# A change to a kernel

A Trainium2 kernel in Tile. Each change is traced through the code before it is run; then its result is given, and at the end why.

## The inputs

From the reference program:

~~~python
kernel_name = 'mk_conv_attn_hybrid_d2_conv_nchw384_56c14c'
~~~

The reference program's inputs, by name, type and shape:

~~~text
x: float32 [8, 384, 32, 32]
L0_conv_norm_w: float32 [384]
L0_conv_in_proj_w: float32 [768, 384]
L0_conv_conv1d_w: float32 [384, 4]
L0_conv_conv1d_b: float32 [384]
L0_conv_x_proj_w: float32 [56, 384]
L0_conv_dt_proj_w: float32 [384, 24]
L0_conv_dt_proj_b: float32 [384]
L0_conv_A_log: float32 [384, 16]
L0_conv_D_param: float32 [384]
L0_conv_out_proj_w: float32 [384, 384]
L0_conv_scale_mod: float32 [1]
L0_conv_dw_w: float32 [384, 3, 3]
L0_conv_dw_b: float32 [384]
L0_conv_res_scale: float32 [1]
L1_attn_Wqkv: float32 [384, 1152]
L1_attn_Wproj: float32 [384, 384]
L1_attn_bproj: float32 [384]
L1_ffn_W1: float32 [1536, 384]
L1_ffn_b1: float32 [1536]
L1_ffn_W2: float32 [384, 1536]
L1_ffn_b2: float32 [384]
~~~

## The kernel

This version passes the check below.

~~~python
from contextlib import ExitStack
import concourse.bass as bass
import concourse.tile as tile
from concourse import mybir
from concourse._compat import with_exitstack
from concourse.masks import make_causal_mask, make_identity
F32 = mybir.dt.float32
BF16 = mybir.dt.bfloat16
AF = mybir.ActivationFunctionType
ALU = mybir.AluOpType
AX = mybir.AxisListType
PSUM = bass.MemoryType.PSUM
DRAM = bass.MemoryType.DRAM
P = 128
B, C, H, W = 8, 384, 32, 32
L = H * W
NC = C // P
HB = 512
NH = L // HB
NT = L // P
NS = 16
RANK = 24
DCONV = 4
HEADS = 6
HD = C // HEADS
FF = 4 * C
NF = FF // P
GROUPS = 5
QMAX = 128.0
QEPS = 1e-5
QCLIP = QMAX - QEPS
FFN_B = GROUPS * (B // GROUPS)
QT = HB // P
MASKED = -1e30
BC0 = 32
DW = BC0 + 2 * NS
PARTS = ((0, 0), (0, 1), (1, 1), (1, 0))
AHEAD = 2
ORDER = (0, 1, 2, 3, 5, 6, 4, 7)
LOG_EXP = "natural_log_exp_and_others"
V_NORM, V_CW, V_CB, V_DTB, V_D, V_DW, V_DWB, V_BP, V_B2, V_ALOG = 0, 1, 5, 6, 7, 8, 17, 18, 19, 20
NV = V_ALOG + NS
@with_exitstack
def kernel_body(
    ctx: ExitStack,
    tc: tile.TileContext,
    x: bass.AP,
    vecs: bass.AP,
    b1: bass.AP,
    scales: bass.AP,
    w_in: bass.AP,
    w_x: bass.AP,
    w_dt: bass.AP,
    w_out: bass.AP,
    w_qkv: bass.AP,
    w_proj: bass.AP,
    w1: bass.AP,
    w2: bass.AP,
    out: bass.AP,
):
    nc = tc.nc
    pin = tc.keep_in_program_order
    const = ctx.enter_context(tc.tile_pool(name="const", bufs=1))
    small = ctx.enter_context(tc.tile_pool(name="small", bufs=4))
    big = ctx.enter_context(tc.tile_pool(name="big", bufs=6))
    mid = ctx.enter_context(tc.tile_pool(name="mid", bufs=12))
    ptp = ctx.enter_context(tc.tile_pool(name="ptp", bufs=2))
    sp = ctx.enter_context(tc.tile_pool(name="scan", bufs=2))
    dram = ctx.enter_context(tc.tile_pool(name="dram", bufs=3, space=DRAM))
    ps = ctx.enter_context(tc.tile_pool(name="ps", bufs=1, space=PSUM))
    def ctile(name, shape, dt=F32):
        return const.tile(shape, dt, name=name, tag=name)
    def btile(name):
        return big.tile([P, NC, L], F32, name=name, tag="big")
    def mtile(name, n=L):
        return mid.tile([P, n], F32, name=name, tag="mid")
    BANKS = {"y": 1, "da": 2, "s": 2, "pt": 2, "av": 1}
    turn = [0]
    def bank(name, tag=None):
        if tag is None:
            turn[0] += 1
            tag = ("s", "pt")[turn[0] % 2]
        return ps.tile([P, HB], F32, name=name, tag=tag, bufs=BANKS[tag])
    def half(h):
        return slice(h * HB, (h + 1) * HB)
    def chunk(c):
        return slice(c * P, (c + 1) * P)
    def load(dst, src):
        nc.sync.dma_start(out=dst, in_=src)
    def weights(name, src):
        w = btile(name).rearrange("p c l -> p (c l)")[:, : NC * 2 * C]
        w = w.rearrange("p (c e) -> p c e", e=2 * C)
        load(w, src.rearrange("(c p) e -> p c e", p=P))
        return w
    spilled = {}
    def spill(key, src, name):
        d = dram.tile([P, L], F32, name=name, tag="sp_" + "_".join(str(k) for k in key[1:]))
        nc.sync.dma_start(out=d, in_=src)
        spilled[key] = d
    nc.scalar.preload_act_table_set(LOG_EXP)
    vec = ctile("vec", [P, NC, NV])
    nc.scalar.dma_start(out=vec, in_=vecs.rearrange("(c p) v -> p c v", p=P))
    wx = ctile("wx", [P, NC, DW])
    nc.vector.memset(wx, 0.0)
    nc.scalar.dma_start(out=wx[:, :, :RANK], in_=w_x[:, :RANK].rearrange("(c p) e -> p c e", p=P))
    nc.scalar.dma_start(out=wx[:, :, BC0:], in_=w_x[:, RANK:].rearrange("(c p) e -> p c e", p=P))
    wdt = ctile("wdt", [P, C])
    for d in range(2):
        nc.scalar.dma_start(out=wdt[d * DW : d * DW + RANK, :], in_=w_dt)
        nc.scalar.dma_start(
            out=wdt[d * DW + RANK : d * DW + RANK + 1, :],
            in_=vecs[:, V_DTB : V_DTB + 1].rearrange("c o -> o c"),
        )
    sc = ctile("sc", [P, 2])
    nc.scalar.dma_start(out=sc, in_=scales.to_broadcast([P, 2]))
    b1t = ctile("b1t", [P, NF])
    nc.scalar.dma_start(out=b1t, in_=b1)
    wout = ctile("wout", [P, NC, C])
    nc.scalar.dma_start(out=wout, in_=w_out.rearrange("(c p) e -> p c e", p=P))
    wv = ctile("wv", [P, NC, C])
    nc.scalar.dma_start(out=wv, in_=w_qkv[:, 2 * C :].rearrange("(c p) e -> p c e", p=P))
    wproj = ctile("wproj", [P, NC, C])
    nc.scalar.dma_start(out=wproj, in_=w_proj.rearrange("(c p) e -> p c e", p=P))
    ident = ctile("ident", [P, P])
    make_identity(nc, ident)
    identb = ctile("identb", [P, P], BF16)
    nc.vector.tensor_copy(identb, ident)
    cmask = mtile("cmask", P)
    make_causal_mask(nc, cmask, mask_val=MASKED)
    cmaskb = ctile("cmaskb", [P, P], BF16)
    nc.vector.tensor_copy(cmaskb, cmask)
    onesc = ctile("onesc", [P, P])
    nc.gpsimd.memset(onesc, 1.0 / C)
    onecol = ctile("onecol", [P, 1])
    nc.gpsimd.memset(onecol, 1.0)
    eps = ctile("eps", [P, 2])
    nc.gpsimd.memset(eps[:, 0:1], 1e-6)
    nc.gpsimd.memset(eps[:, 1:2], 1e-5)
    onerow = ctile("onerow", [P, 1])
    nc.vector.tensor_tensor(
        onerow, ident[:, RANK : RANK + 1], ident[:, DW + RANK : DW + RANK + 1], ALU.add
    )
    amat = ctile("amat", [P, NC, NS])
    nc.scalar.activation(amat, vec[:, :, V_ALOG : V_ALOG + NS], AF.Exp)
    nc.vector.tensor_scalar(amat, amat, -1.0, None, ALU.mult)
    diagd = ctile("diagd", [P, NC, P])
    for c in range(NC):
        nc.vector.tensor_scalar(diagd[:, c, :], ident, vec[:, c, V_D : V_D + 1], None, ALU.mult)
    rssm = ctile("rssm", [P, 1])
    nc.vector.tensor_tensor(rssm, sc[:, 0:1], sc[:, 1:2], ALU.mult)
    rsh = ctile("rsh", [P, 1])
    nc.vector.tensor_scalar(rsh, sc[:, 1:2], 0.5, None, ALU.mult)
    dwbh = ctile("dwbh", [P, NC])
    nc.vector.tensor_scalar(dwbh, vec[:, :, V_DWB], 0.5, None, ALU.mult)
    w1s = dram.tile([C, FF], F32, name="w1s", tag="w1s", bufs=1)
    w2s = dram.tile([FF, C], F32, name="w2s", tag="w2s", bufs=1)
    def binarize(src, dst, nk, nout, per, name, emit):
        gs = nout // GROUPS
        st = {}
        def part(w, k, n):
            return w[k * P : (k + n) * P, :].rearrange("(k p) e -> p k e", p=P)
        def view(k, n):
            t = btile(f"{name}_{k}")
            v = t.rearrange("p c l -> p (c l)")[:, : n * nout].rearrange("p (k e) -> p k e", k=n)
            load(v, part(src, k, n))
            return v
        starts = list(range(0, nk, per))
        @emit
        def _():
            st["ones"] = small.tile([P, P], F32, name=f"ones_{name}", tag="bones", bufs=1)
            nc.vector.memset(st["ones"], 1.0 / (gs * nk * P))
            st["mps"] = bank(f"mps_{name}", "av")
        for k in starts:
            @emit
            def _(k=k, n=min(per, nk - k)):
                v = view(k, n)
                sums = small.tile([P, GROUPS], F32, name=f"sums_{name}_{k}", tag="bsums", bufs=1)
                for g in range(GROUPS):
                    nc.vector.tensor_reduce(
                        sums[:, g : g + 1], v[:, :, g * gs : (g + 1) * gs], AX.XY, ALU.add
                    )
                nc.tensor.matmul(
                    out=st["mps"][:, :GROUPS],
                    lhsT=st["ones"],
                    rhs=sums,
                    start=(k == 0),
                    stop=(k == starts[-1]),
                )
        @emit
        def _():
            st["mean"] = small.tile([P, GROUPS], F32, name=f"mean_{name}", tag="bmean", bufs=1)
            nc.vector.tensor_copy(st["mean"], st["mps"][:, :GROUPS])
        for k in starts:
            @emit
            def _(k=k, n=min(per, nk - k)):
                v = view(k, n)
                for g in range(GROUPS):
                    z = v[:, :, g * gs : (g + 1) * gs]
                    nc.vector.tensor_scalar(z, z, st["mean"][:, g : g + 1], None, ALU.subtract)
                t = btile(f"sg_{name}_{k}")
                sg = t.rearrange("p c l -> p (c l)")[:, : n * nout].rearrange("p (k e) -> p k e", k=n)
                z, sg = v[:, :, : GROUPS * gs], sg[:, :, : GROUPS * gs]
                nc.scalar.activation(sg, z, AF.Sign)
                nc.vector.tensor_tensor(sg, sg, z, ALU.subtract)
                nc.vector.tensor_tensor(z, z, sg, ALU.add)
                nc.vector.memset(v[:, :, GROUPS * gs :], 0.0)
                nc.sync.dma_start(out=part(dst, k, n), in_=v)
    def mean_of(c_of, name):
        m = bank(name)
        for c in range(NC):
            nc.tensor.matmul(out=m, lhsT=onesc, rhs=c_of(c), start=(c == 0), stop=(c == NC - 1))
        return m
    def rstd_of(v, e):
        nc.scalar.activation(v, v, AF.Ln, bias=eps[:, e : e + 1])
        nc.scalar.activation(v, v, AF.Exp, scale=-0.5)
    def squares(src, h, name):
        sqs = []
        for c in range(NC):
            if c % 2 == 0:
                sq = mtile(f"sq_{name}_{h}_{c}").rearrange("p (i l) -> p i l", i=2)
            nc.scalar.activation(sq[:, c % 2, :], src[:, c, half(h)], AF.Square)
            sqs.append(sq[:, c % 2, :])
        return sqs
    def layernorm(src, name, emit):
        dst = src
        st = {}
        for h in range(NH):
            @emit
            def _(h=h):
                mean = mean_of(lambda c: src()[:, c, half(h)], f"mean_{name}_{h}")
                for c in range(NC):
                    nc.vector.tensor_tensor(
                        dst()[:, c, half(h)], src()[:, c, half(h)], mean, ALU.subtract
                    )
                st[h] = squares(dst(), h, name)
        for h in range(NH):
            @emit
            def _(h=h):
                var = mean_of(lambda c: st[h][c], f"var_{name}_{h}")
                rstd_of(var, 1)
                for c in range(NC):
                    nc.vector.tensor_tensor(
                        dst()[:, c, half(h)], dst()[:, c, half(h)], var, ALU.mult
                    )
    def before_scan(b, emit):
        st = {}
        @emit
        def _():
            st["xn"] = btile(f"xn_{b}")
            load(st["xn"], x[b].rearrange("(c p) l -> p c l", p=P))
            st["xd"] = mtile(f"xd_{b}")
        for h in range(NH):
            @emit
            def _(h=h):
                sqs = squares(st["xn"], h, f"n0_{b}")
                ms = mean_of(lambda c: sqs[c], f"ms_{b}_{h}")
                rstd_of(ms, 0)
                for c in range(NC):
                    xc = st["xn"][:, c, half(h)]
                    nc.vector.scalar_tensor_tensor(
                        xc, xc, vec[:, c, V_NORM : V_NORM + 1], ms, ALU.mult, ALU.mult
                    )
        def in_proj(c, i, h):
            mp = bank(f"in_{b}_{c}_{i}_{h}", "av")
            for k in range(NC):
                nc.tensor.matmul(
                    out=mp,
                    lhsT=st["win", c][:, k, i, :],
                    rhs=st["xn"][:, k, half(h)],
                    start=(k == 0),
                    stop=(k == NC - 1),
                )
            nc.scalar.copy(st["up" if i == 0 else "z", c][:, half(h)], mp)
        def conv(c, d, h):
            acc = bank(f"u{d}_{b}_{c}_{h}", "pt")
            up = st["up", c]
            for s in range(DCONV):
                w = vec[:, c, V_CW + DCONV - 1 - s : V_CW + DCONV - s]
                if s == 0:
                    nc.scalar.activation(acc, up[:, half(h)], AF.Copy, scale=w)
                    continue
                lo, hi = h * HB, (h + 1) * HB
                if d == 0:
                    t0, t1 = max(lo, s), hi
                    tap = up[:, t0 - s : t1 - s]
                else:
                    t0, t1 = lo, min(hi, L - s)
                    tap = up[:, t0 + s : t1 + s]
                to = acc[:, t0 - lo : t1 - lo]
                nc.vector.scalar_tensor_tensor(to, tap, w, to, ALU.mult, ALU.add)
            nc.scalar.activation(
                st["u", d, c][:, half(h)], acc, AF.Identity, bias=vec[:, c, V_CB : V_CB + 1]
            )
        def local(c, h):
            acc = bank(f"loc_{b}_{c}_{h}", "pt")
            r0, rows = h * (HB // W), HB // W
            img = acc.rearrange("p (i j) -> p i j", j=W)
            src = st["xn"][:, c, :].rearrange("p (i j) -> p i j", j=W)
            nc.scalar.activation(
                acc, st["xn"][:, c, half(h)], AF.Copy, scale=vec[:, c, V_DW + 4 : V_DW + 5]
            )
            for k in range(9):
                di, dj = k // 3 - 1, k % 3 - 1
                if k == 4:
                    continue
                i0, i1 = max(r0, -di), min(r0 + rows, H - di)
                j0, j1 = max(0, -dj), W - max(0, dj)
                to = img[:, i0 - r0 : i1 - r0, j0:j1]
                nc.vector.scalar_tensor_tensor(
                    to,
                    src[:, i0 + di : i1 + di, j0 + dj : j1 + dj],
                    vec[:, c, V_DW + k : V_DW + k + 1],
                    to,
                    ALU.mult,
                    ALU.add,
                )
            return acc
        for c in range(NC):
            @emit
            def _(c=c):
                w = mtile(f"win_{b}_{c}", NC * 2 * P).rearrange("p (k i e) -> p k i e", k=NC, i=2)
                for i in range(2):
                    load(
                        w[:, :, i, :],
                        w_in[:, i * C + c * P : i * C + (c + 1) * P].rearrange("(k p) e -> p k e", p=P),
                    )
                st["win", c] = w
                st["up", c] = mtile(f"up_{b}_{c}")
                st["z", c] = mtile(f"z_{b}_{c}")
                for d in range(2):
                    st["u", d, c] = mtile(f"u{d}_{b}_{c}")
            for i in range(2):
                for h in range(NH):
                    emit(lambda c=c, i=i, h=h: in_proj(c, i, h), 2.6)
            for d in range(2):
                for h in range(NH):
                    emit(lambda c=c, d=d, h=h: conv(c, d, h), 3.0)
            def gates(c=c):
                st["xc"] = mtile(f"xc_{b}_{c}")
                load(st["xc"], x[b, chunk(c), :])
                accs = [local(c, h) for h in range(NH)]
                with tc.high_priority(offset=60):
                    for t in (st["u", 0, c], st["u", 1, c], st["z", c]):
                        pin(nc.scalar.activation(t, t, AF.Silu))
                    for h in range(NH):
                        pin(
                            nc.scalar.activation(
                                accs[h], accs[h], AF.Tanh, scale=0.5, bias=dwbh[:, c : c + 1]
                            )
                        )
                    pin(nc.scalar.preload_act_table_set(LOG_EXP))
                for h in range(NH):
                    acc, xc = accs[h], st["xc"][:, half(h)]
                    nc.vector.scalar_tensor_tensor(
                        acc, acc, 1.0, st["xn"][:, c, half(h)], ALU.add, ALU.mult
                    )
                    nc.vector.scalar_tensor_tensor(xc, acc, rsh, xc, ALU.mult, ALU.add)
                spill((b, "t", c), st["xc"], f"st_{b}_{c}")
                spill((b, "z", c), st["z", c], f"sz_{b}_{c}")
                usum = mtile(f"us_{b}_{c}")
                nc.vector.tensor_tensor(usum, st["u", 0, c], st["u", 1, c], ALU.add)
                spill((b, "us", c), usum, f"sus_{b}_{c}")
                for d in range(2):
                    spill((b, "u", d, c), st["u", d, c], f"su_{d}_{b}_{c}")
            emit(gates, 14.0)
            for h in range(NH):
                def project(c=c, h=h):
                    xp = bank(f"xp_{b}_{c}_{h}", "pt")
                    for d in range(2):
                        nc.tensor.matmul(
                            out=xp[d * DW : (d + 1) * DW, :],
                            lhsT=wx[:, c, :],
                            rhs=st["u", d, c][:, half(h)],
                            start=True,
                            stop=True,
                        )
                    xd = st["xd"][:, half(h)]
                    if c == 0:
                        nc.scalar.activation(xd, xp, AF.Identity, bias=onerow)
                    else:
                        nc.vector.tensor_tensor(xd, xd, xp, ALU.add)
                emit(project)
        @emit
        def _():
            for d in range(2):
                rows = dram.tile([2 * NS, L], F32, name=f"rows{d}_{b}", tag=f"rows{d}")
                nc.sync.dma_start(out=rows, in_=st["xd"][d * DW + BC0 : (d + 1) * DW, :])
                spilled[b, "rows", d] = rows
        def delta(c, d, h):
            ew = mtile(f"ew{d}_{b}_{c}_{h}").rearrange("p (i l) -> p i l", i=2)
            du = mtile(f"du{d}_{b}_{c}_{h}").rearrange("p (i l) -> p i l", i=2)
            e, w, dl, u = ew[:, 0, :], ew[:, 1, :], du[:, 0, :], du[:, 1, :]
            load(u, spilled[b, "u", d, c][:, half(h)])
            dp = bank(f"dp{d}_{b}_{c}_{h}", "pt")
            r = slice(d * DW, d * DW + RANK + 1)
            nc.tensor.matmul(
                out=dp, lhsT=wdt[r, chunk(c)], rhs=st["xd"][r, half(h)], start=True, stop=True
            )
            nc.scalar.activation(e, dp, AF.Abs)
            nc.scalar.activation(e, e, AF.Exp, scale=-1.0)
            nc.scalar.activation(w, e, AF.Identity, bias=onecol)
            nc.scalar.activation(dl, w, AF.Ln)
            nc.vector.scalar_tensor_tensor(dl, dp, 0.0, dl, ALU.max, ALU.add)
            nc.vector.scalar_tensor_tensor(dp, w, 1.0, e, ALU.subtract, ALU.subtract)
            nc.vector.tensor_tensor(dl, dl, dp, ALU.subtract)
            nc.vector.tensor_tensor(u, u, dl, ALU.mult)
            for i, what in enumerate(("dl", "ud")):
                t = dram.tile([P, HB], F32, name=f"s{what}_{d}_{b}_{c}_{h}", tag=f"sp_{what}_{d}_{c}_{h}")
                nc.sync.dma_start(out=t, in_=du[:, i, :])
                spilled[b, what, d, c, h] = t
        for c in range(NC):
            for d, h in PARTS:
                emit(lambda c=c, d=d, h=h: delta(c, d, h), 3.0)
    class Unit:
        def __init__(self, b, c, part, n):
            self.b, self.c, self.part, self.n = b, c, part, n
            self.d, self.h = PARTS[part]
            self.name = f"{b}_{c}_{part}_{n}"
    units = [
        Unit(b, c, part, n)
        for b in ORDER
        for c in range(NC)
        for part in range(len(PARTS))
        for n in range(0, NS, 2)
    ]
    sst = {}
    def s_load(u):
        if u.n == 0:
            for what in ("ud", "dl"):
                t = sp.tile([P, HB], F32, name=f"{what}_{u.name}", tag=what)
                load(t, spilled[u.b, what, u.d, u.c, u.h])
                sst[what, u.b, u.c, u.part] = t
        for i in range(2):
            r = sp.tile([P, 2, HB], F32, name=f"bc{i}_{u.name}", tag=f"bc{i}", bufs=3 + i)
            rows = spilled[u.b, "rows", u.d][i * NS + u.n : i * NS + u.n + 2, half(u.h)]
            load(r, rows.partition_broadcast(P))
            sst["bc", i, u.name] = r
    def s_first(u):
        g = sp.tile([P, 2, HB], F32, name=f"g_{u.name}", tag="g", bufs=7)
        ud = sst["ud", u.b, u.c, u.part].unsqueeze(1).to_broadcast([P, 2, HB])
        pin(nc.gpsimd.tensor_tensor(g, ud, sst.pop(("bc", 0, u.name)), ALU.mult))
        sst["g", u.name] = g
    def s_scan(u):
        g = sst["g", u.name]
        key = ("carry", u.b, u.c, u.d)
        begins = u.part % 2 == 0
        if begins and u.n == 0:
            sst[key] = sp.tile([P, NS], F32, name=f"carry_{u.name}", tag="carry")
        carry = sst[key]
        for i in range(2):
            n = u.n + i
            da = bank(f"da_{u.name}_{i}", "da")
            nc.scalar.activation(
                da, sst["dl", u.b, u.c, u.part], AF.Exp, scale=amat[:, u.c, n : n + 1]
            )
            first = 0.0 if begins else carry[:, n : n + 1]
            gi, step = g[:, i, :], -1 if u.d else 1
            nc.vector.tensor_tensor_scan(
                gi[:, ::step], da[:, ::step], gi[:, ::step], first, ALU.mult, ALU.add
            )
        if begins:
            end = 0 if u.d else HB - 1
            pin(nc.gpsimd.tensor_copy(carry[:, u.n : u.n + 2], g[:, :, end]))
        pin(nc.gpsimd.tensor_tensor(g, g, sst.pop(("bc", 1, u.name)), ALU.mult))
    def s_sum(u):
        opens = u.part != 2 and u.n == 0
        closes = u.part != 1 and u.n == NS - 2
        if opens:
            sst["y"] = bank(f"y_{u.name}", "y").rearrange("p (j k) -> p j k", k=P)
        y, g = sst["y"], sst.pop(("g", u.name))
        for i in range(2):
            for j in range(QT):
                nc.tensor.matmul(
                    out=y[:, j, :],
                    lhsT=g[:, i, chunk(j)],
                    rhs=ident,
                    is_transpose=True,
                    start=(opens and i == 0 and j == 0),
                    stop=(closes and i == 1),
                    skip_group_check=True,
                )
        if closes:
            yt = sp.tile([P, QT, P], F32, name=f"yt_{u.name}", tag="yt")
            nc.scalar.copy(yt, y)
            sst["yt", u.part] = yt
    def s_gate(u):
        if u.n != NS - 2 or u.part < 2:
            return
        b, c, h = u.b, u.c, u.h
        yts = [sst["yt", 2]] if h == 1 else [sst["yt", 0], sst["yt", 3]]
        both = []
        for what in ("us", "z"):
            t = sp.tile([P, HB], F32, name=f"{what}h_{u.name}", tag=what, bufs=1)
            load(t, spilled[b, what, c][:, half(h)])
            both.append(t)
        us, sz = both
        tp = bank(f"yb_{u.name}")
        nc.tensor.matmul(
            out=tp, lhsT=diagd[:, c, :], rhs=us, start=True, stop=False, skip_group_check=True
        )
        for yt in yts:
            for i in range(QT):
                nc.tensor.matmul(
                    out=tp[:, chunk(i)],
                    lhsT=yt[:, i, :],
                    rhs=ident,
                    is_transpose=True,
                    start=False,
                    stop=(yt is yts[-1] and i == QT - 1),
                    skip_group_check=True,
                )
        gy = sp.tile([P, HB], F32, name=f"gy_{u.name}", tag="gy", bufs=1)
        nc.vector.tensor_tensor(gy, sz, tp, ALU.mult)
        t = dram.tile([P, HB], F32, name=f"sgy_{u.name}", tag=f"sp_gy_{c}_{h}")
        nc.sync.dma_start(out=t, in_=gy)
        spilled[b, "gy", c, h] = t
    def attention(b, emit_ffn, emit):
        st = {}
        @emit
        def _():
            st["t"] = btile(f"t_{b}")
            st["gy"] = btile(f"gy_{b}")
            for h in range(NH):
                for c in range(NC):
                    load(st["gy"][:, c, half(h)], spilled[b, "gy", c, h])
            for c in range(NC):
                load(st["t"][:, c, :], spilled[b, "t", c])
        for h in range(NH):
            for m in range(NC):
                @emit
                def _(m=m, h=h):
                    op = bank(f"op_{b}_{m}_{h}")
                    for c in range(NC):
                        nc.tensor.matmul(
                            out=op,
                            lhsT=wout[:, c, chunk(m)],
                            rhs=st["gy"][:, c, half(h)],
                            start=(c == 0),
                            stop=(c == NC - 1),
                        )
                    to = st["t"][:, m, half(h)]
                    nc.vector.scalar_tensor_tensor(to, op, rssm, to, ALU.mult, ALU.add)
        @emit
        def _():
            for m in range(NC):
                spill((b, "t1", m), st["t"][:, m, :], f"st1_{b}_{m}")
            st["xn"] = st["t"]
            st["wqk"] = weights(f"wqk_{b}", w_qkv[:, : 2 * C])
        layernorm(lambda: st["t"], f"na_{b}", emit)
        for s in range(2):
            for m in range(NC):
                for h in range(NH):
                    @emit
                    def _(s=s, m=m, h=h):
                        if m == 0 and h == 0:
                            st["qk"[s]] = btile(f"{'qk'[s]}_{b}")
                        qp = bank(f"qp_{b}_{s}_{m}_{h}")
                        for c in range(NC):
                            o = s * C + m * P
                            nc.tensor.matmul(
                                out=qp,
                                lhsT=st["wqk"][:, c, o : o + P],
                                rhs=st["xn"][:, c, half(h)],
                                start=(c == 0),
                                stop=(c == NC - 1),
                            )
                        nc.any.tensor_copy(st["qk"[s]][:, m, half(h)], qp)
        for j in range(NT):
            @emit
            def _(j=j):
                if j == 0:
                    st["v"] = btile(f"v_{b}").rearrange("p c l -> p (c l)").rearrange(
                        "p (j e) -> p j e", e=C
                    )
                vp = bank(f"vp_{b}_{j}")
                for c in range(NC):
                    nc.tensor.matmul(
                        out=vp[:, :C],
                        lhsT=st["xn"][:, c, chunk(j)],
                        rhs=wv[:, c, :],
                        start=(c == 0),
                        stop=(c == NC - 1),
                    )
                nc.any.tensor_copy(st["v"][:, j, :], vp[:, :C])
        @emit
        def _():
            st["o"] = btile(f"o_{b}")
        def rows_of(e):
            return slice(e * HD, (e + 1) * HD)
        def blocks_of(n):
            return [(k0, min(k0 + HB, n)) for k0 in range(0, n, HB)]
        def probabilities(c, g, steps):
            nb = g + 1
            def scores(i, qi, n, kb, k0, k1):
                if kb == 0:
                    for e in range(2):
                        st["pr", c, g, i, e] = mtile(f"pr_{b}_{c}_{qi}_{e}")
                    if i == 0:
                        for what in ("nm", "rs"):
                            st[what, c, g] = small.tile(
                                [P, QT, 2, nb], F32, name=f"{what}_{b}_{c}_{g}", tag=f"{what}{nb}"
                            )
                nm, rs = st["nm", c, g], st["rs", c, g]
                ss = [bank(f"s_{b}_{c}_{qi}_{kb}_{e}", "s") for e in range(2)]
                for e in range(2):
                    nc.tensor.matmul(
                        out=ss[e][:, : k1 - k0],
                        lhsT=st["q"][rows_of(e), c, chunk(qi)],
                        rhs=st["k"][rows_of(e), c, k0:k1],
                        start=True,
                        stop=(k1 < n),
                    )
                if k1 == n:
                    for e in range(2):
                        nc.tensor.matmul(
                            out=ss[e][:, k1 - k0 - P : k1 - k0],
                            lhsT=identb,
                            rhs=cmaskb,
                            start=False,
                            stop=True,
                        )
                for e in range(2):
                    s = ss[e][:, : k1 - k0]
                    pr = st["pr", c, g, i, e][:, k0:k1]
                    m = nm[:, i, e, kb : kb + 1]
                    nc.vector.tensor_reduce(m, s, AX.X, ALU.max, negate=True)
                    nc.scalar.activation(
                        pr, s, AF.Exp, bias=m, accum_out=rs[:, i, e, kb : kb + 1]
                    )
            for i in range(QT):
                qi = g * QT + i
                n = (qi + 1) * P
                for kb, (k0, k1) in enumerate(blocks_of(n)):
                    steps(lambda i=i, qi=qi, n=n, kb=kb, k0=k0, k1=k1: scores(i, qi, n, kb, k0, k1))
        def weighted_values(c, g, steps):
            last = (g + 1) * QT - 1
            def factors():
                nm, rs = st["nm", c, g], st["rs", c, g]
                if g == 0:
                    nc.vector.reciprocal(rs, rs)
                    return
                low = small.tile([P, QT, 2, 1], F32, name=f"low_{b}_{c}", tag="low")
                nc.vector.tensor_reduce(low, nm, AX.X, ALU.min)
                nc.vector.tensor_tensor(nm, low.to_broadcast([P, QT, 2, 2]), nm, ALU.subtract)
                nc.scalar.activation(nm, nm, AF.Exp)
                nc.vector.tensor_tensor(rs, rs, nm, ALU.mult)
                nc.vector.tensor_reduce(low, rs, AX.X, ALU.add)
                nc.vector.reciprocal(low, low)
                nc.vector.tensor_tensor(rs, nm, low.to_broadcast([P, QT, 2, 2]), ALU.mult)
            def scaled(i, kb):
                n = (g * QT + i + 1) * P
                k0, k1 = blocks_of(n)[kb]
                for e in range(2):
                    pr = st["pr", c, g, i, e][:, k0:k1]
                    f = st["rs", c, g][:, i, e, kb : kb + 1]
                    nc.scalar.activation(pr, pr, AF.Copy, scale=f)
            def turned(j):
                cols = slice(max(j - g * QT, 0) * P, HB)
                for e in range(2):
                    pt = bank(f"pt_{b}_{c}_{g}_{j}_{e}", "pt")
                    for i in range(max(j - g * QT, 0), QT):
                        nc.tensor.transpose(
                            pt[:, chunk(i)], st["pr", c, g, i, e][:, chunk(j)], ident
                        )
                    ptn = ptp.tile([P, HB], F32, name=f"ptn_{b}_{c}_{g}_{j}_{e}", tag=f"ptn{e}")
                    nc.scalar.copy(ptn[:, cols], pt[:, cols])
                    st["ptn", j, e] = ptn
            def weigh(j):
                if j == 0:
                    st["av"] = bank(f"av_{b}_{c}_{g}", "av")
                cols = slice(max(j - g * QT, 0) * P, HB)
                for e in range(2):
                    hd = 2 * c + e
                    nc.tensor.matmul(
                        out=st["av"][rows_of(e), cols],
                        lhsT=st["v"][:, j, hd * HD : (hd + 1) * HD],
                        rhs=st["ptn", j, e][:, cols],
                        start=(j == 0),
                        stop=(j == last),
                    )
            for j in range(last + 1):
                @steps
                def _(j=j):
                    if j == 0:
                        factors()
                        for i in range(QT):
                            scaled(i, 0)
                    turned(j)
                    if j > 0:
                        weigh(j - 1)
                    if g == 1 and j < QT:
                        scaled(j, 1)
            @steps
            def _():
                weigh(last)
                nc.scalar.copy(st["o"][:, c, half(g)], st["av"])
        waiting = Steps()
        for c in range(NC):
            for g in range(NH):
                made = Steps()
                probabilities(c, g, made)
                emit.extend(spread_over(made, waiting))
                waiting = Steps()
                weighted_values(c, g, waiting)
        emit.extend(waiting)
        feeds = b < FFN_B
        for m in range(NC):
            for h in range(NH):
                @emit
                def _(m=m, h=h):
                    if h == 0:
                        if feeds and m == 0:
                            st["t2"] = btile(f"t2_{b}")
                        to = st["t2"][:, m, :] if feeds else mtile(f"t2_{b}_{m}")
                        load(to, spilled[b, "t1", m])
                        st["to"] = to
                    op = bank(f"ap_{b}_{m}_{h}")
                    for c in range(NC):
                        nc.tensor.matmul(
                            out=op,
                            lhsT=wproj[:, c, chunk(m)],
                            rhs=st["o"][:, c, half(h)],
                            start=(c == 0),
                            stop=(c == NC - 1),
                        )
                    to = st["to"][:, half(h)]
                    nc.vector.scalar_tensor_tensor(
                        to, op, vec[:, m, V_BP : V_BP + 1], to, ALU.add, ALU.add
                    )
                    if h == NH - 1:
                        if feeds:
                            spill((b, "t2", m), st["to"], f"st2_{b}_{m}")
                        else:
                            nc.sync.dma_start(out=out[b, chunk(m), :], in_=st["to"])
        if feeds:
            feed_forward(b, lambda: st["t2"], emit_ffn)
    def quant_scale(mx, name):
        col = small.tile([P, 1], F32, name=f"col_{name}", tag="col")
        nc.vector.tensor_reduce(col, mx, AX.X, ALU.max)
        row = bank(f"row_{name}", "s")
        nc.tensor.transpose(row[:, :P], col.to_broadcast([P, P]), ident)
        s = small.tile([P, 1], F32, name=f"qs_{name}", tag="qs")
        nc.vector.tensor_reduce(s, row[:, :P], AX.X, ALU.max)
        nc.vector.tensor_scalar(s, s, QEPS, None, ALU.add)
        nc.vector.reciprocal(s, s)
        nc.vector.tensor_scalar(s, s, QMAX, None, ALU.mult)
        return s
    def feed_forward(b, t, emit):
        st = {}
        @emit
        def _():
            st["xn"] = t()
            st["mxh"] = small.tile([P, NF], F32, name=f"mxh_{b}", tag="mxh", bufs=1)
            st["mxy"] = small.tile([P, NC], F32, name=f"mxy_{b}", tag="mxy", bufs=1)
        layernorm(t, f"nf_{b}", emit)
        for m in range(NF):
            for h in range(NH):
                @emit
                def _(m=m, h=h):
                    if m % NC == 0 and h == 0:
                        st["h", m // NC] = btile(f"h{m // NC}_{b}")
                    if m % 2 == 0 and h == 0:
                        st["w1"] = mtile(f"w1_{b}_{m}").rearrange("p (c e) -> p c e", c=4)
                        load(
                            st["w1"][:, :NC, :],
                            w1s[:, m * P : (m + 2) * P].rearrange("(c p) e -> p c e", p=P),
                        )
                    hp = bank(f"hp_{b}_{m}_{h}", "s")
                    for c in range(NC):
                        nc.tensor.matmul(
                            out=hp,
                            lhsT=st["w1"][:, c, chunk(m % 2)],
                            rhs=st["xn"][:, c, half(h)],
                            start=(c == 0),
                            stop=(c == NC - 1),
                        )
                    hm = st["h", m // NC][:, m % NC, :]
                    nc.scalar.activation(hm[:, half(h)], hp, AF.Identity, bias=b1t[:, m : m + 1])
                    if h == NH - 1:
                        nc.vector.tensor_reduce(
                            st["mxh"][:, m : m + 1], hm, AX.X, ALU.max, apply_absolute_value=True
                        )
        @emit
        def _():
            st["s1"] = quant_scale(st["mxh"], f"h_{b}")
        for q in range(NF // NC):
            @emit
            def _(q=q):
                hq = st["h", q]
                with tc.high_priority(offset=60):
                    nc.scalar.activation(hq, hq, AF.Gelu, scale=st["s1"])
                    tc.keep_in_program_order(nc.scalar.preload_act_table_set(LOG_EXP))
                nc.vector.tensor_scalar(hq, hq, QCLIP, None, ALU.min)
        for m in range(NC):
            for h in range(NH):
                @emit
                def _(m=m, h=h):
                    if m == 0 and h == 0:
                        st["y"] = btile(f"yf_{b}")
                    if h == 0:
                        for k in range(0, NF, 6):
                            w = mtile(f"w2_{b}_{m}_{k}", 6 * P).rearrange("p (k e) -> p k e", k=6)
                            load(
                                w, w2s[k * P : (k + 6) * P, chunk(m)].rearrange("(k p) e -> p k e", p=P)
                            )
                            st["w2", k // 6] = w
                    yp = bank(f"yp_{b}_{m}_{h}", "s")
                    for k in range(NF):
                        nc.tensor.matmul(
                            out=yp,
                            lhsT=st["w2", k // 6][:, k % 6, :],
                            rhs=st["h", k // NC][:, k % NC, half(h)],
                            start=(k == 0),
                            stop=(k == NF - 1),
                        )
                    ym = st["y"][:, m, :]
                    nc.scalar.activation(
                        ym[:, half(h)], yp, AF.Identity, bias=vec[:, m, V_B2 : V_B2 + 1]
                    )
                    if h == NH - 1:
                        nc.vector.tensor_reduce(
                            st["mxy"][:, m : m + 1], ym, AX.X, ALU.max, apply_absolute_value=True
                        )
        @emit
        def _():
            st["s2"] = quant_scale(st["mxy"], f"y_{b}")
        for m in range(NC):
            @emit
            def _(m=m):
                to = mtile(f"t3_{b}_{m}")
                load(to, spilled[b, "t2", m])
                for h in range(NH):
                    ym = bank(f"yq_{b}_{m}_{h}", "s")
                    nc.vector.tensor_scalar(
                        ym, st["y"][:, m, half(h)], st["s2"], QCLIP, ALU.mult, ALU.min
                    )
                    th = to[:, half(h)]
                    nc.vector.scalar_tensor_tensor(th, ym, -QCLIP, th, ALU.max, ALU.add)
                nc.sync.dma_start(out=out[b, chunk(m), :], in_=to)
    class Steps(list):
        def __call__(self, f, us=2.0):
            self.append((f, us))
    def spread_over(*lists):
        keyed = []
        for k, steps in enumerate(lists):
            total, at = sum(us for _, us in steps), 0.0
            for f, us in steps:
                keyed.append(((at + us / 2) / total, k, (f, us)))
                at += us
        return [e[2] for e in sorted(keyed, key=lambda e: e[:2])]
    def slots(lo, hi):
        def at(f, k):
            if 0 <= k < len(units):
                f(units[k])
        def slot(k):
            at(s_load, k + AHEAD + 1)
            at(s_first, k + AHEAD)
            at(s_scan, k)
            at(s_sum, k - 1)
            at(s_gate, k - 1)
        return [(lambda k=k: slot(k), 5.0) for k in range(lo, hi)]
    def run(*lists):
        for f, _ in spread_over(*lists):
            f()
    def steps_of(stage, *args):
        out = Steps()
        stage(*args, out)
        return out
    per = len(units) // B
    run(steps_of(before_scan, ORDER[0]))
    run(
        slots(-AHEAD - 1, per + 1),
        steps_of(binarize, w1, w1s, NC, FF, 2, "w1")
        + steps_of(binarize, w2, w2s, NF, C, 8, "w2")
        + steps_of(before_scan, ORDER[1]),
    )
    for i in range(B):
        before = steps_of(before_scan, ORDER[i + 2]) if i + 2 < B else []
        fed = Steps()
        rest = steps_of(attention, ORDER[i], fed)
        rest = rest + spread_over(fed, before) if fed else before + rest
        lo = (i + 1) * per + 1
        run(slots(lo, lo + per) if i + 1 < B else [], rest)
def kernel(**inputs):
    import numpy as np
    import concourse.bacc as bacc
    from concourse.bass_utils import run_bass_kernel_spmd
    a = {k: np.asarray(v) for k, v in inputs.items()}
    l0 = {k[len("L0_conv_") :]: v for k, v in a.items() if k.startswith("L0_conv_")}
    col = lambda v: v.reshape(C, -1)
    given = {
        "x": a["x"].reshape(B, C, L),
        "vecs": np.concatenate(
            [
                col(l0["norm_w"]),
                col(l0["conv1d_w"]),
                col(l0["conv1d_b"]),
                col(l0["dt_proj_b"]),
                col(l0["D_param"]),
                col(l0["dw_w"]),
                col(l0["dw_b"]),
                col(a["L1_attn_bproj"]),
                col(a["L1_ffn_b2"]),
                col(l0["A_log"]),
            ],
            axis=1,
        ),
        "b1": a["L1_ffn_b1"].reshape(NF, P).T,
        "scales": np.concatenate([l0["scale_mod"], l0["res_scale"]]).reshape(1, 2),
        "w_in": l0["in_proj_w"].T,
        "w_x": l0["x_proj_w"].T,
        "w_dt": l0["dt_proj_w"].T,
        "w_out": l0["out_proj_w"].T,
        "w_qkv": a["L1_attn_Wqkv"],
        "w_proj": a["L1_attn_Wproj"],
        "w1": a["L1_ffn_W1"].T,
        "w2": a["L1_ffn_W2"].T,
    }
    nc = bacc.Bacc("TRN2", target_bir_lowering=False, num_devices=1, dynamic_dma_scratch_size=32)
    arrays, args = {}, []
    for name, v in given.items():
        v = np.ascontiguousarray(v)
        arrays[f"in_{name}"] = v
        args.append(
            nc.dram_tensor(f"in_{name}", v.shape, mybir.dt.from_np(v.dtype), kind="ExternalInput").ap()
        )
    args.append(nc.dram_tensor("out_0", (B, C, L), F32, kind="ExternalOutput").ap())
    with tile.TileContext(nc) as tc:
        kernel_body(tc, *args)
    r = run_bass_kernel_spmd(nc, [arrays], core_ids=[0])
    return r.results[0]["out_0"].reshape(B, C, H, W)
~~~

## The check

Each version is built for the chip and then run in the instruction-level simulator with its race detector on. The run must end, and the outputs must be finite and agree with the reference within bounds. A version can fail by a data race, a semaphore race, a deadlock, NaN or inf, wrong values, a read of memory that it has not written, or a refusal by the build. The simulator fills memory that was never written with NaN and refuses most reads of bytes that still belong to an earlier tile. Tile gives a tile its slot at its first write; tiles of one tag take their slots in the order in which the code first writes them, while other ready work may be reordered; a deadlock over slots is found when the kernel is built.

## Change 1, to the kernel above

~~~diff
--- before.py
+++ after.py
@@ -242,7 +242,7 @@
                     nc.vector.tensor_tensor(
                         dst()[:, c, half(h)], dst()[:, c, half(h)], var, ALU.mult
                     )
-    def before_scan(b, emit):
+    def before_scan(b, tag, emit):
         st = {}
         @emit
         def _():
@@ -261,7 +261,7 @@
                         xc, xc, vec[:, c, V_NORM : V_NORM + 1], ms, ALU.mult, ALU.mult
                     )
         def in_proj(c, i, h):
-            mp = bank(f"in_{b}_{c}_{i}_{h}", "av")
+            mp = bank(f"in_{b}_{c}_{i}_{h}", tag)
             for k in range(NC):
                 nc.tensor.matmul(
                     out=mp,
@@ -867,18 +867,20 @@
         stage(*args, out)
         return out
     per = len(units) // B
-    run(steps_of(before_scan, ORDER[0]))
+    run(steps_of(before_scan, ORDER[0], "s"))
     run(
         slots(-AHEAD - 1, per + 1),
         steps_of(binarize, w1, w1s, NC, FF, 2, "w1")
         + steps_of(binarize, w2, w2s, NF, C, 8, "w2")
-        + steps_of(before_scan, ORDER[1]),
+        + steps_of(before_scan, ORDER[1], "s"),
     )
     for i in range(B):
-        before = steps_of(before_scan, ORDER[i + 2]) if i + 2 < B else []
         fed = Steps()
         rest = steps_of(attention, ORDER[i], fed)
-        rest = rest + spread_over(fed, before) if fed else before + rest
+        before = []
+        if i + 2 < B:
+            before = steps_of(before_scan, ORDER[i + 2], "av" if fed else "s")
+        rest = rest + spread_over(fed, before) if fed else spread_over(rest, before)
         lo = (i + 1) * per + 1
         run(slots(lo, lo + per) if i + 1 < B else [], rest)
 def kernel(**inputs):
~~~

### Trace

1. The diff, hunk by hunk.
   - `before_scan(b, tag, emit)`: a new parameter for the PSUM tag.
   - `in_proj`: `mp` goes to `tag` instead of `"av"`, so to "s" (2 banks) or "av" (1 bank).
   - The first two `run` calls pass `"s"`.
   - Main loop: `before` is built after `rest`, with "av" if `fed` is non-empty and "s" otherwise. In the case without FFN, `before + rest` becomes `spread_over(rest, before)`. This touches the order of first writes in tags "mid" (12 slots), "big" (6), "s" and "pt" (2 each).

2. Do the calls bind? `stage(*args, out)` gives `before_scan(b, "s", out)`, which matches. `fed` is already filled when tested, because `attention` calls `feed_forward(b, lambda: st["t2"], emit_ffn)` while the steps are collected. At i=7, `spread_over(rest, [])` has a zero total but an empty loop, so nothing is divided. All three bind.

3. Prologue: `mp` in "s" is filled by three matmuls and emptied by `nc.scalar.copy`. It is a [P, 512] F32 tile, one 2 KiB bank, which the Trainium skill's PSUM page gives as the limit for one matmul output. "av" is then left to `mps`, whose accumulation stays open across steps. Nothing is wrong here.

4. Which trips are new? `FFN_B` = 5, so b<5 feeds. `ORDER` gives i=0..3 (b=0..3) with FFN, where `before` stays on "av" and the order is as before. i=4 (b=5) and i=5 (b=6) have no FFN and a non-empty `before`, so only they interleave attention with `before_scan`.

5. "big" in those trips: in code order attention holds at most four at once (`t`, `wqk`, `q`, `k`, then `t`, `q`, `k`, `v`, then `q`, `k`, `v`, `o`), and `before_scan` adds `xn`. That makes 5 of 6, so it fits.

6. "mid" needs the merged order. `rest` has 33 steps up to `o`, 36 of `scores`, 42 of weighted values and 6 of projection: 117 equal steps. `before` totals 6 + 3×42.4 + 2 + 36 = 171.2. A rest step k sits at (k+0.5)/117. For c=1 of `before`, counting starts at 48.4: in_proj at .302, .317, .332, .348; conv at .364, .381, .399, .416; gates at 79.8/171.2 = .4661; project at .513, .525. The slots list does not alter the relative order inside `rest`.

7. Attention's own demand: `scores` first-writes two `pr` tiles per query block, 8 per (c, g). While the (0,1) group is being turned, (1,0) is being filled. With g=1, `turned(j)` reads every i for j=0..4, so `i=0` is released only after `turned(4)`. Alone, this peaks at 8+4 = 12, exactly the 12 slots.

8. Now the merged walk at i=4. At index 33, `xd` is live from c=0. The four (0,0) blocks (8 `pr`), `win` and `up` give 11. Index 37 adds two `pr` of (0,1), making 13. Does that jam? `turned(0)` at index 38 needs no later mid tile and frees two, so it closes there. Then `z`, `u0`, `u1` come in while the old `pr` leave.

9. At index 47 (.406) the live set is `xd`, `up`, `z`, `u0`, `u1` and 8 `pr` of (0,1): 13. The last conv, at .416, frees `up` and writes an already placed `u1`, so this also resolves. The set is then exactly 12: `xd`, `z`, `u0`, `u1`, 8 `pr`.

10. The next merge, indices 50..62, is w0, m0, w1, w2, m1, w3, w4, and so on, with m = scores (1,0) and w = turned for (0,1). m0 is index 51 (.440), w2 is 53 (.457), m1 is 54 (.4658), then gates (.4661), then w3 (55) and w4 (56). The mid queue from here is: two `pr` of m0, two of m1, then `xc`, then `usum`.

11. Who can free a slot for that queue?
   - `z`: after its Silu and its spill. Neither needs `xc`, so if the spill is moved ahead, one slot comes free. It serves the first `pr` of m0.
   - `u0`, `u1`: read by `usum` (`nc.vector.tensor_tensor(usum, ...)`), whose tile is behind `xc` in the queue.
   - `xd`: read until the `delta` steps at the end.
   - The 8 `pr`: the earliest are released by `turned(4)`.
   So the second `pr` of m0 can only be served through `turned(4)`.

12. Can `turned(4)` run ahead? It takes "pt" banks. In `gates`, `accs = [local(c, h) for h in range(NH)]` takes both "pt" banks, and its code position precedes w3 and w4. Tiles of one tag are first written in code order, so the banks of `turned(3)` and `turned(4)` come after the two `accs`.

13. When are the `accs` released? Their last reader is `scalar_tensor_tensor(xc, acc, rsh, xc, ...)`, which needs `xc` loaded. `load(st["xc"], ...)` is the first write of `xc`, behind the blocked `pr` tiles. The loop closes: second `pr` of m0 → release by `turned(4)` → a "pt" bank → end of `accs` → `xc` → that same `pr`.

14. Could reordering break it? Running other ready work early frees only `z`, while five slots are needed before `xc` gets one. `turned(0..2)` precede the `accs` but release no `pr`. No other tile in the 12 has an independent last reader. Correction to step 8: letting index 37 through rested on "pt" being free there, which it was; here it is not.

15. The old order `before + rest` finished every `before_scan` mid tile in code before the first `pr`, so this cycle did not exist. "av" against "s" for `mp` plays no part in it.

16. Weighing: bindings, "big" and the new bank tag hold. The mid/pt cycle at i=4 follows from the fixed first-write order, not from timing, so the build's slot allocation should find no way forward. The forecast is a deadlock over slots, found during the build.

Verdict before the run: it deadlocks (chance of passing: 5 in 100).

### Result

The version deadlocked.

~~~text
DeadlockException: Deadlock detected!
Tile pt_5_0_1_3_0_22939 (needed by I-22940, InstMatmult from kernel.py::662) is waiting for a slot of tag 'pt' of pool 'ps' (bufs=2); all of that tag's slots are held by loc_4_1_0_22855, loc_4_1_1_22865.
Tile pr_5_1_0_1_22724 (needed by I-22736, InstActivation from kernel.py::627) is waiting for a slot of tag 'mid' of pool 'mid' (bufs=12); all of that tag's slots are held by pr_5_0_4_0_22244, pr_5_0_4_1_22245, pr_5_0_5_0_22402, pr_5_0_5_1_22403, pr_5_0_6_0_22484, pr_5_0_6_1_22485, pr_5_0_7_0_22596, pr_5_0_7_1_22597, pr_5_1_0_0_22723, u0_4_1_22129, u1_4_1_22130, xd_4_21180.
Tile s_5_1_1_0_1_22798 (needed by I-22800, InstMatmult from kernel.py::606) is waiting for a slot of tag 's' of pool 'ps' (bufs=2); all of that tag's slots are held by s_5_1_0_0_1_22728, s_5_1_1_0_0_22797.
Tile ush_6_1_3_14_23675 (needed by I-23676, InstDMACopy from kernel.py::89) is waiting for a slot of tag 'us' of pool 'scan' (bufs=1); all of that tag's slots are held by ush_6_1_2_14_23335.
Tile zh_6_1_3_14_23677 (needed by I-23678, InstDMACopy from kernel.py::89) is waiting for a slot of tag 'z' of pool 'scan' (bufs=1); all of that tag's slots are held by zh_6_1_2_14_23337.
Tile t_6_25178 (needed by I-25186, InstDMACopy from kernel.py::89) is waiting for a slot of tag 'big' of pool 'big' (bufs=6); all of that tag's slots are held by gy_6_25179, k_5_21676, o_5_22088, q_5_21518, v_5_21802, xn_4_21178.
Tile yt_6_1_3_14_23673 (needed by I-23674, InstTensorCopy from kernel.py::484) is waiting for a slot of tag 'yt' of pool 'scan' (bufs=2); all of that tag's slots are held by yt_6_1_0_14_22627, yt_6_1_2_14_23333.
Tile y_6_2_0_0_23732 (needed by I-23733, InstMatmult from kernel.py::473) is waiting for a slot of tag 'y' of pool 'ps' (bufs=1); all of that tag's slots are held by y_6_1_3_0_23377.
[cut]
~~~

## Trying a fix

Steps 10 to 13 found it: `pr_5_1_0_1` waits for "mid", and `pt_5_0_1_3_0` for banks held by `loc_4_1_0` and `loc_4_1_1`. `spread_over(rest, before)` set it off. `before` must interleave only with the 33 steps preceding `scores`; more slots would need SBUF.

~~~diff
--- before.py
+++ after.py
@@ -881,5 +881,9 @@
         if i + 2 < B:
             before = steps_of(before_scan, ORDER[i + 2], "av" if fed else "s")
-        rest = rest + spread_over(fed, before) if fed else spread_over(rest, before)
+        opening = 3 + NH * (3 * NC + 2) + NT
+        if fed:
+            rest = rest + spread_over(fed, before)
+        else:
+            rest = spread_over(rest[:opening], before) + rest[opening:]
         lo = (i + 1) * per + 1
         run(slots(lo, lo + per) if i + 1 < B else [], rest)
~~~

`opening` is 3 + 22 + 8 = 33, so every `before_scan` mid tile precedes the first `pr`. In code order, at most six such tiles meet four layernorm squares: 10 of 12. "big" needs five of 6, and "s" and "pt" tiles end within their steps there. "av" stays free of `in_proj`. The remaining risk is a fault outside the slot counts, such as activation ordering around `gates`; the in-order walk makes a deadlock unlikely. Chance of passing: 90 in 100.

The patched version passed the check.

The run confirms that steps of attention and `before_scan` can still be interleaved in the trips without FFN, with `in_proj` on "s"; the patched version was not run on a chip. The patch cures the fault. In those trips it gives up the interleaving of `before_scan` with `scores` and the steps after it. "`before` must interleave only with the 33 steps" is too strong: the run shows that this placement is enough, not that it is the only one, and the kernel above passes with `before + rest`, with no interleaving there.

## Why change 1 failed

The deciding rule comes from the statement of the check: tiles of one tag are first written in the order in which the code writes them. A waiting tile therefore also holds back every later tile of its tag, and two full tags can block each other.

On a chip. The build stops while the instructions are being ordered, so no program exists and nothing reaches a chip.

The trace in hindsight. The forecast was right. Steps 10 to 13 decided it; the merge positions (.4658 for m1, .4661 for `gates`) recount correctly.

In step 14, "five slots are needed before `xc` gets one" counts the slot of `xc` itself: by step 10's own queue four `pr` tiles precede `xc`, whose slot is the fifth. One free slot is still too few.

The message settles step 11's conditional about `z`: `z_4_1` is absent from the printed "mid" holders and `pr_5_1_0_0` is present. The patched version bears out step 15: it keeps "s" for `mp` and passes.

To carry over. When the order of steps that share slot tags changes, write out the code order of first writes in each shared tag and check that the waits close no cycle: unless enough other slots of the tag can come free without it, the step that frees a slot must not depend, directly or through other tags, on a tile that waits for that slot or comes behind the waiting tile in its tag.
